# A change to a kernel

A Trainium2 kernel in raw Bass. Each change is traced through the code before it is run; then its result is given, and at the end why.

## The inputs

From the reference program:

~~~python
kernel_name = 'mk_adaln_attn_ffn_d1_seqx_r4_f3e687'
~~~

The reference program's inputs, by name, type and shape:

~~~text
x: float32 [4, 512, 512]
fside_BxSxS_0: float32 [4, 512, 512]
cond_512: float32 [4, 128]
L0_cond_w: float32 [512]
L0_cond_u: float32 [512]
L0_attn_Wq: float32 [512, 2048]
L0_attn_Wk: float32 [512, 2048]
L0_attn_Wv: float32 [512, 2048]
L0_attn_Wo: float32 [2048, 512]
L0_attn_betas: float32 [1, 16, 1, 128]
L0_cond2_w: float32 [512]
L0_cond2_u: float32 [512]
L0_ffn_W1: float32 [2048, 512]
L0_ffn_W2: float32 [512, 2048]
L0_ffn_W3: float32 [2048, 512]
~~~

## The kernel

This version passes the check below. Parts that the changes do not touch are left out, as marked.

~~~python
from contextlib import ExitStack
import concourse.bass as bass
from concourse import mybir
F32 = mybir.dt.float32
F32R = mybir.dt.float32r
ALU = mybir.AluOpType
ACT = mybir.ActivationFunctionType
AX_X = mybir.AxisListType.X
P = 128
NB = 4
T = 512
C = 512
NC = C // P
H = 16
SEG = 128
NSEG = T // SEG
NG = 8
NN = NB * NG
HID = 2048
SCALE = float(P) ** -0.5
RSQ = float(HID) ** -0.5
NEG = -3.0e38
# ... lines 23 to 30 left out
    def wait_ge(self, sem, value):
        if value > self.past.get(sem.name, 0):
            self.past[sem.name] = value
            self.e.wait_ge(sem, value)
def seg(s):
    return slice(SEG * s, SEG * s + SEG)
TILES = [(i, b, c) for i, b, cs in ((0, 0, (0, 1, 2, 3)), (0, 1, (0, 1, 2, 3)), (1, 0, (0, 1, 2, 3)),
                                    (0, 2, (0, 1, 2, 3)), (1, 1, (0, 1)), (0, 3, (0, 1, 2, 3)), (1, 1, (2, 3)),
                                    (1, 2, (0, 1, 2, 3)), (1, 3, (0, 1, 2, 3))) for c in cs]
NT = len(TILES)
NA = 24
# ... lines 42 to 51 left out
for _i in range(8):
    for name, cost in HADAMARD:
        if name != "mult":
            STEPS.append((name, _i, cost))
        elif _i > 0:
            if _i == 2:
                STEPS += [(z, 0, c) for z, c in MODULATE[1:]]
            STEPS.append((name, _i - 1, cost))
            if _i == 1:
                STEPS.append(MODULATE[0][:1] + (0, 0))
STEPS += [("mult", 7, 300)] + [(name, 1, cost) for name, cost in MODULATE]
# ... lines 63 to 68 stand in the diff
def shared_out():
# ... lines 70 to 76 stand in the diff
                if name == "mult" and not gate:
                    break
                if name == "zload" and (n < NN - 1 if i == 1 else n < NN - NG):
# ... lines 80 to 95 left out
FROOM = (1400, 1400, 1900, 1900)
LAST_ROOM = (3500, 3500, 3500, 3500)
def shared_out_ffn():
    upto, at, left = {}, 0, 0
    for u in range(17):
        for k in range(4):
            left = min(left, 0) + (FROOM if u else LAST_ROOM)[k]
            while at < len(FSTEPS) and left > 0:
                left -= FSTEPS[at][2]
                at += 1
            upto[u, k] = at
# ... lines 107 to 116 stand in the diff
        if n + 1 < NN:
            stream += [("k", n + 1), ("q", n + 1)]
    stream += [("1", 0), ("3", 0)] + [("o", 8 * 7 + i) for i in range(8)] + [("2", 0)]
    for g in range(1, 2 * NG):
        stream += [("1", g), ("3", g), ("2", g)]
# ... lines 122 to 127 stand in the diff
    last = {}
    for i in range(NW):
        while STREAM[i][0] in "o2" and last.get(at % NRING) in (PLACE["1", 0], PLACE["3", 0]):
            at += 1
        slot.append(at % NRING)
        before.append(last.get(at % NRING, -1))
        last[at % NRING] = i
# ... lines 135 to 148 stand in the diff
SPLIT = [i for i in range(NW) if not again(i)]
NS = len(SPLIT)
# ... lines 151 to 159 left out
def adaln_attn_ffn(nc, xT_d, fT_d, cond_d, wu_d, wq_d, wk_d, wv_d, wo_d, betas_d,
                   w1_d, w3_d, w2_d, ident_d, mask_d, had_d, out_d):
    beta_s = nc.dram_tensor("beta_s", [2, H, P], F32).ap()
# ... lines 163 to 165 left out
    high_s = {k: nc.dram_tensor(f"high_{k}", [8, P, 1024], F32).ap() for k in "vkqo"}
    low_s = {k: nc.dram_tensor(f"low_{k}", [8, P, 1024], F32).ap() for k in "vkqo"}
    weights_d = {"q": wq_d, "k": wk_d, "v": wv_d, "o": wo_d, "1": w1_d, "3": w3_d}
    with ExitStack() as ctx:
        def sb(stack, name, shape, dt=F32):
            return stack.enter_context(nc.sbuf_tensor(name, shape, dt))
        def sems(names):
            return [ctx.enter_context(nc.semaphore(n)) for n in names.split()]
        G = [ctx.enter_context(nc.psum_tensor(f"psG{i}", [P, 512], F32)) for i in range(2)]
        X = [ctx.enter_context(nc.psum_tensor(f"psX{i}", [P, 512], F32)) for i in range(2)]
        Y = [ctx.enter_context(nc.psum_tensor(f"psY{i}", [P, 512], F32)) for i in range(2)]
        Z = [ctx.enter_context(nc.psum_tensor(f"psZ{i}", [P, 512], F32)) for i in range(2)]
        yh = [sb(ctx, f"yh{i}", [P, NC, T], F32R) for i in range(2)]
# ... lines 179 to 181 left out
        yl = [sb(ctx, f"yl{i}", [P, NC, T], F32R) for i in range(2)]
# ... lines 183 to 190 left out
        ends = sb(ctx, "ends", [P, 2, NB, 2, NC])
        last = sb(ctx, "last", [P, 2])
# ... lines 193 to 195 left out
        kx = [sb(two, f"kx{i}", [P, T]) for i in range(2)]
        EK, EKV, EU, EUV, NF, DF, ER, OY = (
            sb(two, n, [P, T]) for n in ("EK", "EKV", "EU", "EUV", "NF", "DF", "ER", "OY"))
# ... lines 199 to 201 left out
        three = ExitStack()
# ... lines 203 to 211 left out
        hh = [sb(ctx, "hh0", [P, 2, T], F32R)]
        hl = [sb(ctx, "hl0", [P, 2, T], F32R)]
# ... lines 214 to 219 stand in the diff
        kT = sb(one, "kT", [P, 2, T])
        sq = sb(one, "sq", [P, 2, T])
# ... lines 222 to 224 left out
        S = sb(one, "S", [P, 2, T])
# ... lines 226 to 233 left out
        etmp = [sb(one, f"etmp{i}", [P, T]) for i in range(2)]
        ident = sb(one, "ident", [P, P])
        mask = sb(one, "mask", [P, P])
# ... lines 237 to 244 left out
        kx2 = [sb(ctx, f"kx2{i}", [P, T]) for i in range(2)]
        EK2, EKV2, EU2, EUV2, NF2, DF2, OY2, NBK2, DBK2 = (
            sb(ctx, n, [P, T]) for n in ("EK2", "EKV2", "EU2", "EUV2", "NF2", "DF2", "OY2", "NBK2", "DBK2"))
# ... lines 248 to 253 left out
        d_cb, d_wu, d_bt, d_id, d_mk, d_om, d_be, d_had, d_ho = sems(
            "d_cb d_wu d_bt d_id d_mk d_om d_be d_had d_ho")
        d_b = sems("d_b0 d_b1")
        d_h = sems("d_h0 d_h1")
# ... lines 258 to 263 stand in the diff
        d_back = sems("d_back0 d_back1 d_back2 d_back3 d_back4 d_back5")
        d_xb = sems("d_xb0 d_xb1 d_xb2 d_xb3")
        d_x1 = sems("d_x10 d_x11 d_x12 d_x13")
        d_rs = sems("d_rs0 d_rs1 d_rs2 d_rs3")
        d_z1, d_zr = sems("d_z1 d_zr")
# ... lines 269 to 282 stand in the diff
        def ring(i):
            return wh[SLOT[i]], wl[SLOT[i]]
# ... lines 285 to 289 left out
        def wait_split(w, i):
            if again(i):
                w.wait_ge(d_back[SLOT[i]], 32 * fetches(SLOT[i], i + 1))
                return
            if by_scalar(i):
                w.wait_ge(a_wh, HI_A[i + 1])
            else:
                w.wait_ge(p_wh, HI_P[i + 1])
            wait_low(w, i, 1)
# ... lines 299 to 318 left out
        def halves(i, half):
            s = stage[(2 * SPLIT_NO[i] + half) % NSTAGE]
            hi, lo = ring(i)
# ... lines 322 to 327 left out
        sets = [(NF[:, :], DF[:, :], NBK[:, :], DBK[:, :], EU[:, :], EUV[:, :]),
                (qT[:, 0, :], qT[:, 1, :], sq[:, 0, :], sq[:, 1, :], kT[:, 0, :], kT[:, 1, :])]
        ers = [ER[:, :], etmp[0][:, :], etmp[1][:, :], pT[:, 0, :]]
# ... lines 331 to 343 stand in the diff
            return ers[t] if t < 4 else ER[:, :]
        def er_count(t):
            return sum(1 for f in FIRSTS if f <= t)
# ... lines 347 to 353 stand in the diff
        def bank_of(u, k):
            return [X[0], X[1], G[0], G[1]][k]
# ... lines 356 to 367 left out
        def tensor(e):
            w = Passed(e)
            def three(out, lh, ll, rh, rl, first, last, check=False):
                e.matmul(out, lh, rh, start=first, stop=False, skip_group_check=check)
                e.matmul(out, lh, rl, start=False, stop=False, skip_group_check=check)
                return e.matmul(out, ll, rh, start=False, stop=last, skip_group_check=check)
            def wait_y(b):
# ... lines 375 to 399 stand in the diff
                b, i = n // NG, PLACE["v", n]
                hi, lo = ring(i)
                if part == 0:
                    wait_split(w, i)
                    wait_y(b)
                    w.wait_ge(a_qm, 2 * (n - 1) + half + 1)
                rows = slice(256 * half + 128 * part, 256 * half + 128 * part + 128)
                for c in range(NC):
                    cols = slice(256 * c, 256 * c + 256)
# ... lines 409 to 412 left out
            def kq_part(n, kind, j, part):
                b, i = n // NG, PLACE[kind, n]
                hi, lo = ring(i)
                if part == 0:
                    wait_split(w, i)
                    if kind == "q":
# ... lines 419 to 428 stand in the diff
                              c == 0, c == NC - 1)
                if part == 1:
                    m.then_inc(pe_k if kind == "k" else pe_q, 1)
            def wo(m, dc):
# ... lines 433 to 441 left out
                for half in range(2):
                    at = PLACE["o", 8 * m + 2 * dc + half]
                    hi, lo = ring(at)
                    wait_split(w, at)
                    for r in range(8):
                        cols = slice(128 * r, 128 * r + 128)
# ... lines 448 to 450 left out
            def turn_k(n):
                w.wait_ge(d_id, 16)
                for j in range(2):
                    w.wait_ge(v_sk, 2 * n + j + 1)
                    if n == 0:
                        w.wait_ge(a_qm, j + 1)
                    else:
                        w.wait_ge(a_pt, 2 * (n - 1) + j + 1)
                    for s in range(3):
                        m = e.transpose(Y[j][:, seg(s)], sk[:, j, seg(s)], ident[:, :])
# ... lines 461 to 467 stand in the diff
                    else:
                        w.wait_ge(v_jn, 8 * (n - 1) + 7 + j)
                    for s in range(NSEG):
                        m = e.matmul(X[j][:, seg(s)], qT[:, j, seg(s)], kT[:, j, seg(s)], start=True, stop=True)
# ... lines 472 to 539 left out
            def up(u, j, kind, bank):
                g, b = ffn[u]
                i = PLACE[kind, g]
                hi, lo = ring(i)
# ... lines 544 to 629 left out
            for u in range(1, NU + 1):
# ... lines 631 to 641 left out
                hi, lo = ring(i)
# ... lines 643 to 646 left out
                for dc in range(NC):
# ... lines 648 to 652 left out
                    for j in range(2):
                        cols = slice(512 * j + 128 * dc, 512 * j + 128 * dc + 128)
# ... lines 655 to 657 left out
        def vector(e):
            w = Passed(e)
            at = [4 * 0]
# ... lines 661 to 669 stand in the diff
            def mu(t):
# ... lines 671 to 677 stand in the diff
                e.tensor_scalar(set_of(t)[4], kx_of(t)[:, :], ucut[:, i, c:c + 1], None,
                                ALU.min).then_inc(v_mu, 1)
            def scan(t, name):
                i, b, c = TILES[t]
                d = dec[:, b, i, c:c + 1]
                db = d.to_broadcast([P, T])
                nf, df, nbk, dbk, eu, euv = set_of(t)
                gn, end = gain[:, b, i, c:c + 1], ends[:, 0, b, i, c:c + 1]
# ... lines 686 to 693 left out
                elif name == "di":
                    w.wait_ge(v_df, t + 1)
                    w.wait_ge(v_c, 14)
                    w.wait_ge(v_db, t)
                    e.tensor_scalar(last[:, 0:1], df[:, T - 1:T], end, None, ALU.mult).then_inc(v_di, 1)
                elif name == "ni":
                    w.wait_ge(v_nf, t + 1)
# ... lines 701 to 711 stand in the diff
                    mn(after(t))
                elif name == "mu":
                    mu(after(t))
                elif name == "n2":
                    w.wait_ge(v_nb, t + 1)
# ... lines 717 to 792 left out
            def low_o(m):
                i = PLACE["o", m]
                for half in range(2):
                    hi, lo, raw = halves(i, half)
# ... lines 797 to 822 left out
            def recalled(n, s):
                lo = 0 if s < 3 else 1
# ... lines 825 to 841 left out
            def join(n, s):
                for j in range(2):
# ... lines 844 to 848 left out
                    else:
                        w.wait_ge(v_t2, 6 * n + 2 * (s - 1) + j + 1)
                        e.scalar_tensor_tensor(pT[:, j, seg(s)], X[j][:, seg(s)], st[:, 3, j, s:s + 1],
                                               t2[:, j, s - 1, :], ALU.mult, ALU.add).then_inc(v_jn, 1)
            def low_att(n):
# ... lines 854 to 864 stand in the diff
                else:
                    w.wait_ge(pe_am, 6 * (n - 1) + 4 + j + 1)
                e.scalar_tensor_tensor(dst[:, j, :], src[:, j, :], 1.0, etmp[j][:, :], ALU.add,
                                       ALU.max).then_inc(v_sk if kind == "k" else v_sq, 1)
# ... lines 869 to 904 left out
            def gains():
# ... lines 906 to 910 left out
                e.tensor_scalar(flat[1], flat[0], -1.0, 1.0, ALU.mult, ALU.add).then_inc(v_c, 1)
                w.wait_ge(v_c, 11)
                e.scalar_tensor_tensor(flat[1], flat[0], 1.0, flat[1], ALU.add, ALU.mult).then_inc(v_c, 1)
                w.wait_ge(v_c, 12)
# ... lines 915 to 965 stand in the diff
                maxima(n, 0)
                maxima(n, 1)
                sigma(n, "q", 0)
# ... lines 969 to 1026 left out
            for u in range(1, NU + 1):
# ... lines 1028 to 1033 left out
                for dc in range(NC):
                    w.wait_ge(pe_2, 4 * (u - 1) + dc + 1)
                    w.wait_ge(d_x[b], 16)
                    w.wait_ge(v_x, 4 * (u - 3) + dc + 1)
                    e.tensor_tensor(x[:, b % 2, dc, :], x[:, b % 2, dc, :], downs[dc][:, :], ALU.add).then_inc(v_x, 1)
# ... lines 1039 to 1045 stand in the diff
                w.wait_ge(a_yh, er_count(t - 1))
                w.wait_ge(p_yl, er_count(t - 1))
            elif t - 1 < NA:
# ... lines 1049 to 1051 left out
        def scalar(e):
# ... lines 1053 to 1055 left out
            def split_hi(upto):
                while split[0] < min(upto, NW):
                    i = split[0]
                    split[0] += 1
                    if again(i) or not by_scalar(i):
                        continue
                    wait_used(w, BEFORE[i])
                    for half in range(2):
                        L = 2 * SPLIT_NO[i] + half
                        hi, lo, raw = halves(i, half)
                        w.wait_ge(d_w[L % NSTAGE], 16 * (L // NSTAGE + 1))
                        e.activation(hi, raw, ACT.Copy).then_inc(a_wh, 1)
            def exp_k(t):
                if t < NT:
                    w.wait_ge(v_mn, t + 1)
                    e.activation(ek_of(t)[:, :], ek_of(t)[:, :], ACT.Exp).then_inc(a_ek, 1)
            def exp_u(t):
                if t < NT:
                    i, b, c = TILES[t]
                    eu = set_of(t)[4]
                    w.wait_ge(v_mu, t + 1)
                    e.activation(eu, eu, ACT.Exp, bias=wu[:, 2 * i + 1, c:c + 1]).then_inc(a_eu, 1)
            def exp_r(t):
                if TILES[t][0] == 0:
                    sem, value = er_sem(t)
                    w.wait_ge(sem, value)
                    e.activation(er_of(t), er_of(t), ACT.Exp, scale=-1.0).then_inc(a_er, 1)
# ... lines 1083 to 1090 stand in the diff
                    if t >= NA:
                        wait_attention(w)
                    e.dma_start(kx_of(t)[:, :], fT_d[b, :, c, :]).then_inc(d_kx[t % 2], 16)
            def load_r(t):
                after = [f for f in FIRSTS if f > t]
                if TILES[t][0] == 0 and after and t > 2:
                    _, b, c = TILES[after[0]]
                    w.wait_ge(v_d3, t + 1)
                    e.dma_start(ER[:, :], xT_d[b, :, c, :]).then_inc(d_er[0], 16)
            def high_y(t):
                i, b, c = TILES[t]
                if i == 0:
# ... lines 1103 to 1109 stand in the diff
                    e.activation(had[:, :], hadf[:, :], ACT.Copy).then_inc(a_had, 1)
                w.wait_ge(v_lv, 8 * i + 8)
                w.wait_ge(pe_h, 2 * i)
                e.activation(HH[:, :], HA[i % 2][:, :], ACT.Copy).then_inc(a_h, 1)
# ... lines 1114 to 1161 left out
            def behind_ffn(u, k):
                for name, t, _ in FSTEPS[late[0]:FUPTO.get((u, k), late[0])]:
# ... lines 1164 to 1173 left out
                    elif name == "zh":
                        w.wait_ge(v_zt, 4 * b + c + 1)
                        w.wait_ge(v_xb, 32)
                        w.wait_ge(d_x1[3], 64)
                        e.activation(zh[b][:, c, :], ZS[t % 2][:, :], ACT.Copy).then_inc(a_zh, 1)
                late[0] = FUPTO.get((u, k), late[0])
            late = [0]
# ... lines 1181 to 1198 stand in the diff
                w.wait_ge(p_vs, 2 * (n - 1))
                e.activation(v[n % 2][:, 2 * h:2 * h + 2, :, 0:P],
                             (G if n > 1 else Z)[h][:, :].rearrange("p (t h d) -> p t h d", t=2, h=2),
                             ACT.Copy).then_inc(a_v, 1)
# ... lines 1203 to 1208 left out
            def exp_s(n, j):
                w.wait_ge(v_mx, 2 * n + j + 1)
                w.wait_ge(v_rd, n)
                for s in range(NSEG):
                    m = e.activation(S[:, j, seg(s)], S[:, j, seg(s)], ACT.Exp, bias=st[:, 1, j, s:s + 1],
                                     scale=SCALE, accum_out=st[:, 2, j, s:s + 1])
                m.then_inc(a_p, 1)
            def copy_pt(n):
                for j in range(2):
                    w.wait_ge(pe_pt, 2 * n + j + 1)
                    w.wait_ge(pe_at, 2 * (n - 1) + j + 1)
                    e.activation(pT[:, j, :], Y[j][:, :], ACT.Copy).then_inc(a_pt, 1)
            def high_att(n):
                for j in range(2):
# ... lines 1223 to 1228 stand in the diff
                g = n % NG
                w.wait_ge(d_b[0], 16)
                w.wait_ge(v_t2, 6 * n)
                e.dma_start(bet[:, :], beta_s[0, 2 * g:2 * g + 2, :].rearrange("(o h) d -> o (h d)", o=1).to_broadcast(
                    [P, 256])).then_inc(d_be, 16)
            def load_ombeta(n):
                g = n % NG
                w.wait_ge(d_b[1], 16)
                w.wait_ge(p_vs, 2 * n)
                e.dma_start(omb[:, :], beta_s[1, 2 * g:2 * g + 2, :].rearrange("(o h) d -> o (h d)", o=1).to_broadcast(
                    [P, 256])).then_inc(d_om, 16)
# ... lines 1240 to 1257 left out
            w.wait_ge(a_c, 1)
            e.activation(dec0[:, :, :], dec0[:, :, :], ACT.Exp, scale=-1.0).then_inc(a_c, 1)
            w.wait_ge(v_c, 1)
            e.activation(tf[:, 1, :], tf[:, 0, :], ACT.Exp, scale=-1.0).then_inc(a_c, 1)
            exp_k(0)
# ... lines 1263 to 1303 stand in the diff
                here = PLACE["v", nx] if more else PLACE["1", 0]
                if n > 0:
                    copy_kq(n, "q", 1, G[1])
# ... lines 1307 to 1388 left out
        def gpsimd(e):
# ... lines 1390 to 1392 left out
            def split_w(upto):
                while split[0] < min(upto, NW):
                    i = split[0]
                    split[0] += 1
                    if again(i) or by_vector(i):
                        continue
                    wait_used(w, BEFORE[i])
                    for half in range(2):
                        L = 2 * SPLIT_NO[i] + half
                        hi, lo, raw = halves(i, half)
                        w.wait_ge(d_w[L % NSTAGE], 16 * (L // NSTAGE + 1))
                        if by_scalar(i):
                            w.wait_ge(a_wh, HI_A[i] + half + 1)
                        else:
                            e.tensor_scalar(hi, raw, 1.0, 0.0, ALU.mult, ALU.add).then_inc(p_wh, 1)
                            w.wait_ge(p_wh, HI_P[i] + half + 1)
                        e.tensor_tensor(lo, raw, hi, ALU.subtract).then_inc(p_wl, 1)
# ... lines 1410 to 1416 stand in the diff
                    w.wait_ge(a_eu, t + 1)
                    w.wait_ge(v_n2, t if t >= 4 else t - 1)
                    eu, ev = set_of(t)[4:6]
                    e.tensor_tensor(ev, eu, kx_of(t)[:, :], ALU.mult).then_inc(p_euv, 1)
            def one_more(t):
                if TILES[t][0] == 0:
                    er = er_of(t)
                    w.wait_ge(a_er, er_count(t))
                    e.tensor_scalar(er, er, 1.0, 1.0, ALU.mult, ALU.add).then_inc(p_er, 1)
            def low_y(t):
# ... lines 1427 to 1433 stand in the diff
            def behind(n, k):
                for name, i, _ in STEPS[at[0]:UPTO[n, k]]:
# ... lines 1436 to 1454 left out
            def scale_v(n):
                for j in range(2):
                    if n == 0:
                        w.wait_ge(v_v, 2)
                    else:
                        w.wait_ge(a_v, 2 * n)
                    w.wait_ge(d_om, 16 * (n + 1))
                    w.wait_ge(pe_pv, 2 * n)
                    e.tensor_tensor(vs[:, :, j, :], v[n % 2][:, :, j, 0:P],
                                    omb[:, 128 * j:128 * j + 128].rearrange("p (a d) -> p a d", a=1).to_broadcast(
                                        [P, NSEG, P]), ALU.mult).then_inc(p_vs, 1)
            def low_h(u, j):
# ... lines 1467 to 1491 stand in the diff
                here = PLACE["v", nx] if more else PLACE["1", 0]
                behind(n, 0)
                split_w(here + 3)
# ... lines 1495 to 1534 left out
        def sync(e):
# ... lines 1536 to 1556 left out
            def load_w(upto):
                while load[0] < min(upto, NW):
                    i = load[0]
                    load[0] += 1
                    if not again(i):
                        load_half(i, 0)
# ... lines 1563 to 1569 stand in the diff
                    e.dma_start(hi[:, :].bitcast(F32), high_s[kind][m % 8]).then_inc(d_back[SLOT[i]], 16)
                    e.dma_start(lo[:, :].bitcast(F32), low_s[kind][m % 8]).then_inc(d_back[SLOT[i]], 16)
            def keep(upto):
                while save[0] < min(upto, NW):
                    i = save[0]
                    save[0] += 1
                    if kept(i):
                        kind, m = STREAM[i]
                        wait_split(w, i)
                        hi, lo = ring(i)
                        e.dma_start(high_s[kind][m % 8], hi[:, :].bitcast(F32)).then_inc(d_keep[SLOT[i]], 16)
                        e.dma_start(low_s[kind][m % 8], lo[:, :].bitcast(F32)).then_inc(d_keep[SLOT[i]], 16)
# ... lines 1582 to 1609 left out
                    e.dma_start(xb[:, dc, :], xT_d[b, :, dc, :]).then_inc(d_xb[b], 16)
            e.dma_start(cb, cond_d.to_broadcast([P, NB * P])).then_inc(d_cb, 16)
# ... lines 1612 to 1630 stand in the diff
                here = PLACE["v", nx] if more else PLACE["1", 0]
                behind(n, 0)
                keep(here + 2)
# ... lines 1634 to 1725 left out
    ident = np.eye(P, dtype=np.float32)
    mask = np.where(np.tril(np.ones((P, P), bool)), np.float32(0), np.float32(NEG)).astype(np.float32)
# ... lines 1728 to 1749 left out
~~~

## The check

Each version is built for the chip and then run in the instruction-level simulator with its race detector on. The run must end, and the outputs must be finite and agree with the reference within bounds. A version can fail by a data race, a semaphore race, a deadlock, NaN or inf, wrong values, a read of memory that it has not written, or a refusal by the build. The simulator fills memory that was never written with NaN and refuses most reads of bytes that still belong to an earlier tile. The race detector takes semaphore waits and drains, with what follows from them, as order. Queue order serves between TensorE's matmuls and transposes, except in the row-tile case below; on another engine it does not order a compute instruction's write after an earlier compute instruction's read, whatever the distance. It also counts as data races, when nothing orders them, two engines on one PSUM bank and 32-partition quadrant, reads included; two matmuls from different row tiles of one tiling mode into one bank and quadrant; and two Pool instructions in which different Q7 cores both read or both write the same 16 partitions, the cores being counted from each operand's start partition. A wait on an engine's compute instruction covers its earlier compute instructions. Most reads of SBUF or PSUM bytes last written under another tensor's name are refused, padding included.

## Change 1, to the kernel above

~~~diff
--- before.py
+++ after.py
@@ -63,6 +63,7 @@
 NSLOT = 8
 ROOM = (700, 1000, 1000, 1400, 900, 700, 900, 1000)
 BURST_ROOM = (700, 900, 2200, 4500, 3600, 4800, 2900, 4400)
+FIRST_ROOM = (0, 0, 0, 0, 900, 700, 900, 1000)
 FIRST_BURST_ROOM = (700, 900, 2200, 4500, 2200, 600, 2900, 4400)
 def is_burst(n):
     return n % 4 == 0 and n > 0
@@ -70,7 +71,8 @@
     upto, at, left = {}, 0, 0
     for n in range(NN):
         for k in range(NSLOT):
-            left = min(left, 0) + (FIRST_BURST_ROOM if n == 4 else BURST_ROOM if is_burst(n) else ROOM)[k]
+            left = min(left, 0) + (FIRST_ROOM if n == 0 else FIRST_BURST_ROOM if n == 4 else
+                                   BURST_ROOM if is_burst(n) else ROOM)[k]
             gate = k in (1, 2, 3)
             while at < len(STEPS) and left > 0:
                 name, i, cost = STEPS[at]
@@ -107,10 +109,11 @@
     assert at == len(FSTEPS)
     return upto
 FUPTO = shared_out_ffn()
+RAW = [("k", 0), ("v", 0), ("q", 0), ("v", 1)]
 def weight_stream():
-    stream = [("v", 0), ("k", 0), ("q", 0)]
+    stream = []
     for n in range(NN):
-        if n + 1 < NN:
+        if 0 < n < NN - 1:
             stream.append(("v", n + 1))
         if is_burst(n):
             stream += [("o", 8 * (n // 4 - 1) + i) for i in range(8)]
@@ -122,6 +125,7 @@
     return stream
 STREAM = weight_stream()
 PLACE = {x: i for i, x in enumerate(STREAM)}
+PLACE["v", 1] = -1
 NW = len(STREAM)
 def places():
     slot, before, at = [], [], 0
@@ -135,14 +139,18 @@
         at += 1
     return slot, before
 SLOT, BEFORE = places()
+def first_of(kind, m):
+    if kind == "o":
+        return PLACE["o", m % 8 + (8 if m % 8 >= 4 else 0)]
+    return PLACE[kind, m % 8 + (8 if (kind, m % 8) in RAW else 0)]
 def kept(i):
     kind, m = STREAM[i]
-    return kind in "vkq" and m < 8 or kind == "o" and (m < 4 or 12 <= m < 16)
+    return kind in "vkqo" and first_of(kind, m) == i
 def again(i):
     kind, m = STREAM[i]
-    return kind in "vkq" and m >= 8 or kind == "o" and m >= 8 and not kept(i)
+    return kind in "vkqo" and first_of(kind, m) < i
 def by_scalar(i):
-    return STREAM[i][0] in "ovk132" or i < 3
+    return STREAM[i][0] in "ovk132"
 def by_vector(i):
     kind, m = STREAM[i]
     return kind == "o" and 4 <= m < 8
@@ -214,6 +222,13 @@
         sb(ctx, "pad", [P, 512])
         one = ExitStack()
         xb = sb(one, "xb", [P, NC, T])
+        begin = ExitStack()
+        wr = [sb(begin, f"wr{i}", [P, 1024]) for i in range(4)]
+        oys = [sb(begin, f"oys{i}", [P, T]) for i in range(4)]
+        kxb = [sb(begin, f"kxb{i}", [P, T]) for i in range(2)]
+        EKb = sb(begin, "EKb", [P, T])
+        EKVb = sb(begin, "EKVb", [P, T])
+        begin.close()
         ah = sb(one, "ah", [P, 16, 256], F32R)
         al = sb(one, "al", [P, 16, 256], F32R)
         qT = sb(one, "qT", [P, 2, T])
@@ -258,6 +273,8 @@
         d_o = sems("d_o0 d_o1")
         d_zs = sems("d_zs0 d_zs1")
         d_kx = sems("d_kx0 d_kx1")
+        d_kb = sems("d_kb0 d_kb1")
+        d_wr = sems("d_wr0 d_wr1 d_wr2 d_wr3")
         d_er = sems("d_er0 d_er1 d_er2 d_er3")
         d_w = sems("d_w0 d_w1 d_w2 d_w3")
         d_keep = sems("d_keep0 d_keep1 d_keep2 d_keep3 d_keep4 d_keep5")
@@ -269,14 +286,15 @@
         d_x = sems("d_xx0 d_xx1 d_xx2 d_xx3")
         pe_kt, pe_s, pe_u, pe_am, pe_pt, pe_pv, pe_at = sems("pe_kt pe_s pe_u pe_am pe_pt pe_pv pe_at")
         pe_v, pe_k, pe_q, pe_o, pe_h, pe_1, pe_3, pe_2 = sems("pe_v pe_k pe_q pe_o pe_h pe_1 pe_3 pe_2")
-        a_c, a_bt, a_ek, a_eu, a_er, a_e1, a_yh, a_wh = sems("a_c a_bt a_ek a_eu a_er a_e1 a_yh a_wh")
+        a_c, a_bt, a_ek, a_eu, a_er, a_e1, a_di, a_ni, a_yh, a_wh = sems(
+            "a_c a_bt a_ek a_eu a_er a_e1 a_di a_ni a_yh a_wh")
         a_kn, a_p, a_v, a_kc, a_km, a_ke, a_qc, a_qm, a_qe, a_pt, a_at = sems(
             "a_kn a_p a_v a_kc a_km a_ke a_qc a_qm a_qe a_pt a_at")
         a_had, a_h, a_ho, a_zs, a_zh, a_f, a_hh = sems("a_had a_h a_ho a_zs a_zh a_f a_hh")
         v_c, v_bt, v_one, v_mn, v_mu, v_nf, v_nb, v_df, v_db, v_ni, v_n2, v_di, v_d2, v_d3, v_rc, v_oy, v_wl = sems(
             "v_c v_bt v_one v_mn v_mu v_nf v_nb v_df v_db v_ni v_n2 v_di v_d2 v_d3 v_rc v_oy v_wl")
-        v_mr, v_mx, v_mem, v_rz, v_dl, v_t2, v_rd, v_jn, v_al, v_sk, v_sq, v_v, v_xb = sems(
-            "v_mr v_mx v_mem v_rz v_dl v_t2 v_rd v_jn v_al v_sk v_sq v_v v_xb")
+        v_mr, v_mx, v_mem, v_rz, v_dl, v_t2, v_rd, v_jn, v_al, v_sk, v_sq, v_v, v_kc, v_xb = sems(
+            "v_mr v_mx v_mem v_rz v_dl v_t2 v_rd v_jn v_al v_sk v_sq v_v v_kc v_xb")
         v_lv, v_hl, v_zt, v_zl, v_f1, v_f3, v_x = sems("v_lv v_hl v_zt v_zl v_f1 v_f3 v_x")
         p_wh, p_wl, p_ekv, p_euv, p_er, p_yl, p_vs, p_zl, p_hl = sems(
             "p_wh p_wl p_ekv p_euv p_er p_yl p_vs p_zl p_hl")
@@ -331,13 +349,28 @@
         def set_of(t):
             return set2 if t >= NA else sets[t % 2 if t < 4 else 0]
         def ek_of(t):
-            return EK2 if t >= NA else EK
+            return EK2 if t >= NA else EKb if t in (1, 3) else EK
         def ekv_of(t):
-            return EKV2 if t >= NA else EKV
+            return EKV2 if t >= NA else EKVb if t in (1, 3) else EKV
         def kx_of(t):
-            return (kx2 if t >= NA else kx)[t % 2]
+            return (kx2 if t >= NA else kxb if t in (2, 3) else kx)[t % 2]
+        def wait_kx(w, t):
+            if t in (2, 3):
+                w.wait_ge(d_kb[t % 2], 16)
+            else:
+                w.wait_ge(d_kx[t % 2], 16 * max(t // 2, 1))
         def oy_of(t):
-            return OY2 if t >= NA else OY
+            return OY2 if t >= NA else oys[t] if t < 4 else OY
+        def wait_kc(w, n, j):
+            if n == 0:
+                w.wait_ge(v_kc, j + 1)
+            else:
+                w.wait_ge(a_kc, 2 * n + j - 1)
+        def wait_begin(w):
+            w.wait_ge(a_yh, 4)
+            w.wait_ge(p_yl, 4)
+            w.wait_ge(v_oy, 4)
+            w.wait_ge(pe_v, 4)
         def after(t):
             return t + 1 if t + 1 != NA else NT
         def er_of(t):
@@ -347,7 +380,9 @@
         def er_sem(t):
             return (d_er[t], 16) if t < 4 else (d_er[0], 16 * (er_count(t) - 3))
         cb = S[:, 0, :]
-        bt = S[0:H, 1, 0:P]
+        bt, br, bo = (S[:, 1, 16 * i:16 * i + 16] for i in range(3))
+        def spread(a):
+            return a.rearrange("h (a b) -> (h a) b", b=16)
         ffn = [(NG * half + g, b) for half in range(2) for g in range(NG) for b in (2 * half, 2 * half + 1)]
         NU = len(ffn)
         downs = [Y[0], Y[1], Z[0], Z[1]]
@@ -375,25 +410,24 @@
                 w.wait_ge(a_yh, 4 * b + 4)
                 w.wait_ge(p_yl, 4 * b + 4)
             def chunk(c):
-                for i, j in ((1, 0), (1, 1), (0, 0), (0, 1), (2, 0), (2, 1), (3, 0), (3, 1)):
-                    kind = STREAM[i][0]
-                    hi, lo = ring(i)
-                    wait_split(w, i)
-                    w.wait_ge(a_yh, c + 1)
-                    w.wait_ge(p_yl, c + 1)
+                w.wait_ge(v_oy, c + 1)
+                for i, j in ((0, 0), (0, 1), (2, 0), (2, 1), (1, 0), (1, 1), (3, 0), (3, 1)):
+                    kind, n = RAW[i]
+                    w.wait_ge(d_wr[i], 16)
                     if kind == "v":
-                        bank = (G if i == 0 else Z)[j]
+                        if c == NC - 2:
+                            w.wait_ge(v_d3, NC)
                         for p in range(2):
                             rows = slice(256 * j + 128 * p, 256 * j + 128 * p + 128)
-                            cols = slice(256 * c, 256 * c + 256)
-                            m = three(bank[:, 256 * p:256 * p + 256], yh[0][:, c, rows], yl[0][:, c, rows],
-                                      hi[:, cols], lo[:, cols], c == 0 and p == 0, c == NC - 1, True)
+                            m = e.matmul((G if n == 0 else Z)[j][:, 256 * p:256 * p + 256], oys[c][:, rows],
+                                         wr[i][:, 256 * c:256 * c + 256], start=c == 0 and p == 0, stop=c == NC - 1,
+                                         skip_group_check=True)
                         if c == NC - 1:
                             m.then_inc(pe_v, 1)
                     else:
                         cols = slice(256 * c + 128 * j, 256 * c + 128 * j + 128)
-                        m = three((X if kind == "k" else Y)[j][:, :], hi[:, cols], lo[:, cols], yh[0][:, c, :],
-                                  yl[0][:, c, :], c == 0, c == NC - 1, True)
+                        m = e.matmul((X if kind == "k" else Y)[j][:, :], wr[i][:, cols], oys[c][:, :],
+                                     start=c == 0, stop=c == NC - 1, skip_group_check=True)
                         if c == NC - 1:
                             m.then_inc(pe_k if kind == "k" else pe_q, 1)
             def v_part(n, half, part):
@@ -419,10 +453,11 @@
                         w.wait_ge(a_km, 2 * n + j + 1)
                     elif is_burst(n - 1):
                         w.wait_ge(v_xb, 4 * ((n - 1) // 4 - 1) + j + 3)
-                    else:
+                    elif n > 1:
                         w.wait_ge(a_v, 2 * n + j - 1)
                     if n == 1:
                         w.wait_ge(v_v, j + 1)
+                        wait_y(0)
                 for c in (0, 1) if part == 0 else (2, 3):
                     cols = slice(256 * c + 128 * j, 256 * c + 128 * j + 128)
                     m = three(G[j][:, :], hi[:, cols], lo[:, cols], yh[b % 2][:, c, :], yl[b % 2][:, c, :],
@@ -461,7 +496,7 @@
                     m.then_inc(pe_kt, 1)
             def scores(n):
                 for j in range(2):
-                    w.wait_ge(a_kc, 2 * n + j + 1)
+                    wait_kc(w, n, j)
                     w.wait_ge(a_qc, 2 * n + j + 1)
                     if n == 0:
                         w.wait_ge(a_km, j + 1)
@@ -661,9 +696,9 @@
             def mn(t):
                 if t >= NT:
                     return
-                w.wait_ge(d_kx[t % 2], 16 * (t // 2 + 1))
-                w.wait_ge(v_df, t)
-                w.wait_ge(p_ekv, t)
+                wait_kx(w, t)
+                w.wait_ge(v_df, t if t >= 4 else t - 1)
+                w.wait_ge(p_ekv, t if t >= 4 else t - 1)
                 if t == NA:
                     wait_attention(w)
                 e.tensor_scalar(ek_of(t)[:, :], kx_of(t)[:, :], 30.0, None, ALU.min).then_inc(v_mn, 1)
@@ -671,7 +706,7 @@
                 if t >= NT:
                     return
                 i, b, c = TILES[t]
-                w.wait_ge(d_kx[t % 2], 16 * (t // 2 + 1))
+                wait_kx(w, t)
                 w.wait_ge(v_c, 6)
                 w.wait_ge(v_n2, t if t >= 4 else t - 1)
                 w.wait_ge(v_d2, t if t >= 4 else t - 1)
@@ -701,11 +736,18 @@
                     w.wait_ge(v_nb, t)
                     e.tensor_scalar(last[:, 1:2], nf[:, T - 1:T], end, None, ALU.mult).then_inc(v_ni, 1)
                 elif name == "db":
-                    w.wait_ge(v_di, t + 1)
+                    if t < 4:
+                        w.wait_ge(a_di, t + 1)
+                    else:
+                        w.wait_ge(v_di, t - 3)
+                    w.wait_ge(v_oy, t - 1 if t < 4 else t)
                     e.tensor_tensor_scan(dbk[:, ::-1], db, df[:, ::-1], last[:, 0:1], ALU.mult,
                                          ALU.add).then_inc(v_db, 1)
                 elif name == "nb":
-                    w.wait_ge(v_ni, t + 1)
+                    if t < 4:
+                        w.wait_ge(a_ni, t + 1)
+                    else:
+                        w.wait_ge(v_ni, t - 3)
                     e.tensor_tensor_scan(nbk[:, ::-1], db, nf[:, ::-1], last[:, 1:2], ALU.mult,
                                          ALU.add).then_inc(v_nb, 1)
                 elif name == "mn":
@@ -854,11 +896,16 @@
                 for j in range(2):
                     h = 2 * (n % 4) + j
                     w.wait_ge(a_at, 2 * n + j + 1)
+                    if n == 0:
+                        wait_begin(w)
                     e.tensor_tensor(al[:, :, 32 * h:32 * h + 32], Y[j][:, :].rearrange("p (s j) -> p j s", j=16),
                                     ah[:, :, 32 * h:32 * h + 32], ALU.subtract).then_inc(v_al, 1)
             def sigma(n, kind, j):
                 src, dst = (kT, sk) if kind == "k" else (qT, sq)
-                w.wait_ge(a_kc if kind == "k" else a_qc, 2 * n + j + 1)
+                if kind == "k":
+                    wait_kc(w, n, j)
+                else:
+                    w.wait_ge(a_qc, 2 * n + j + 1)
                 w.wait_ge(a_ke if kind == "k" else a_qe, 2 * n + j + 1)
                 if kind == "k":
                     w.wait_ge(pe_am, 6 * (n - 1) + 2 + j + 1)
@@ -915,51 +962,46 @@
                 e.reciprocal(flat[3], flat[1]).then_inc(v_c, 1)
                 w.wait_ge(v_c, 13)
                 e.tensor_tensor(flat[2], flat[0], flat[3], ALU.mult).then_inc(v_c, 1)
-            HEAD = ("di", "db", "mn", "ni", "nb", "d2", "n2", "mu")
-            TAIL = ("d3", "rc0", "rc1", "rc2", "rc3", "oy")
-            scan(0, "df")
+            def first_tile(t):
+                scan(t, "df")
+                if t < 3:
+                    mn(t + 1)
+                scan(t, "nf")
+                scan(t, "db")
+                if t < 3:
+                    mu(t + 1)
+                for name in ("nb", "d2", "n2", "d3", "rc0", "rc1", "rc2", "rc3", "oy"):
+                    scan(t, name)
             mu(0)
             gains()
-            scan(0, "nf")
-            for name in HEAD:
-                scan(0, name)
-            scan(1, "df")
-            scan(1, "nf")
-            for name in HEAD:
-                scan(1, name)
-            for name in TAIL:
-                scan(0, name)
-            scan(2, "df")
-            scan(2, "nf")
-            for name in HEAD:
-                scan(2, name)
+            first_tile(0)
             w.wait_ge(a_bt, 1)
             e.tensor_scalar_add(bt, bt, 1.0).then_inc(v_bt, 1)
             w.wait_ge(v_bt, 1)
-            e.reciprocal(S[0:H, 1, P:2 * P], bt).then_inc(v_bt, 1)
+            e.reciprocal(br, bt).then_inc(v_bt, 1)
             w.wait_ge(v_bt, 2)
-            e.tensor_scalar(S[0:H, 1, 2 * P:3 * P], S[0:H, 1, P:2 * P], -1.0, 1.0, ALU.mult, ALU.add).then_inc(v_bt, 1)
+            e.tensor_scalar(bo, br, -1.0, 1.0, ALU.mult, ALU.add).then_inc(v_bt, 1)
+            first_tile(1)
+            first_tile(2)
+            first_tile(3)
             for t in v:
                 e.memset(t[:, :, :, P:P + 1], 1.0)
             e.memset(mem0[:, 0:P], 0.0)
             e.memset(mem0[:, P:P + 1], 1.0 / P)
             e.memset(delta[:, :, P:P + 1], 1.0).then_inc(v_one, 1)
-            for name in TAIL:
-                scan(1, name)
-            scan(3, "df")
-            scan(3, "nf")
-            for name in HEAD:
-                scan(3, name)
-            for name in TAIL:
-                scan(2, name)
-            for name in TAIL:
-                scan(3, name)
+            mn(4)
+            mu(4)
+            def keys(j):
+                w.wait_ge(pe_k, j + 1)
+                e.tensor_copy(kT[:, j, :], X[j][:, :]).then_inc(v_kc, 1)
+            keys(0)
+            keys(1)
+            sigma(0, "k", 0)
+            sigma(0, "k", 1)
             for h in range(2):
                 w.wait_ge(pe_v, h + 1)
                 e.tensor_copy(v[0][:, 2 * h:2 * h + 2, :, 0:P],
                               G[h][:, :].rearrange("p (t h d) -> p t h d", t=2, h=2)).then_inc(v_v, 1)
-            sigma(0, "k", 0)
-            sigma(0, "k", 1)
             for n in range(NN):
                 nx = n + 1
                 more = nx < NN
@@ -1039,7 +1081,7 @@
                     if dc % 2 == 1:
                         behind_ffn(u, 2 + dc // 2)
         def wait_oy_free(w, t):
-            if t == 0:
+            if t <= 4:
                 return
             i, b, c = TILES[t - 1]
             if i == 0:
@@ -1083,8 +1125,19 @@
                     if t < 4:
                         w.wait_ge(a_er, t + 1)
                         e.activation(er_of(t), er_of(t), ACT.Identity, bias=1.0).then_inc(a_e1, 1)
+            def ends_of(t):
+                i, b, c = TILES[t]
+                nf, df = set_of(t)[0:2]
+                end = ends[:, 0, b, i, c:c + 1]
+                w.wait_ge(v_c, 14)
+                w.wait_ge(v_df, t + 1)
+                w.wait_ge(v_db, t)
+                e.activation(last[:, 0:1], df[:, T - 1:T], ACT.Copy, scale=end).then_inc(a_di, 1)
+                w.wait_ge(v_nf, t + 1)
+                w.wait_ge(v_nb, t)
+                e.activation(last[:, 1:2], nf[:, T - 1:T], ACT.Copy, scale=end).then_inc(a_ni, 1)
             def load_k(t):
-                if 2 <= t < NT:
+                if 4 <= t < NT:
                     _, b, c = TILES[t]
                     w.wait_ge(p_ekv, t - 1)
                     w.wait_ge(p_euv, t - 1)
@@ -1103,7 +1156,7 @@
                     w.wait_ge(v_oy, t + 1)
                     if b >= 2:
                         w.wait_ge(pe_q, 2 * NG * (b - 1))
-                    e.activation(yh[b % 2][:, c, :], OY[:, :], ACT.Copy).then_inc(a_yh, 1)
+                    e.activation(yh[b % 2][:, c, :], oy_of(t)[:, :], ACT.Copy).then_inc(a_yh, 1)
             def high_w2(i):
                 if i == 0:
                     w.wait_ge(d_had, 16)
@@ -1181,18 +1234,23 @@
             def copy_kq(n, kind, j, bank):
                 w.wait_ge(pe_k if kind == "k" else pe_q, 2 * n + j + 1)
                 w.wait_ge(pe_s, 2 * (n - 1) + j + 1)
+                if n == 0:
+                    w.wait_ge(v_oy, 4)
                 e.activation((kT if kind == "k" else qT)[:, j, :], bank[:, :], ACT.Copy).then_inc(
                     a_kc if kind == "k" else a_qc, 1)
             def exp_kq(n, kind, j, bank):
+                relu_kq(n, kind, j, bank)
+                w.wait_ge(a_km if kind == "k" else a_qm, 2 * n + j + 1)
+                e.activation(etmp[j][:, :], etmp[j][:, :], ACT.Exp, scale=-1.0).then_inc(
+                    a_ke if kind == "k" else a_qe, 1)
+            def relu_kq(n, kind, j, bank):
+                w.wait_ge(pe_k if kind == "k" else pe_q, 2 * n + j + 1)
                 if kind == "k":
                     w.wait_ge(v_sq, 2 * (n - 1) + j + 1)
                 else:
                     w.wait_ge(v_sk, 2 * n + j + 1)
                 e.activation(etmp[j][:, :], bank[:, :], ACT.Relu, scale=-1.0).then_inc(
                     a_km if kind == "k" else a_qm, 1)
-                w.wait_ge(a_km if kind == "k" else a_qm, 2 * n + j + 1)
-                e.activation(etmp[j][:, :], etmp[j][:, :], ACT.Exp, scale=-1.0).then_inc(
-                    a_ke if kind == "k" else a_qe, 1)
             def copy_v(n, h):
                 w.wait_ge(pe_v, 2 * n + h + 1)
                 w.wait_ge(pe_u, 6 * (n - 2) + 6)
@@ -1223,6 +1281,8 @@
                     h = 2 * (n % 4) + j
                     w.wait_ge(pe_at, 2 * n + j + 1)
                     w.wait_ge(pe_o, 8 * (n // 4))
+                    if n == 0:
+                        wait_begin(w)
                     e.activation(ah[:, :, 32 * h:32 * h + 32], Y[j][:, :].rearrange("p (s j) -> p j s", j=16),
                                  ACT.Copy).then_inc(a_at, 1)
             def load_beta(n):
@@ -1263,41 +1323,32 @@
             exp_u(0)
             w.wait_ge(d_bt, 16)
             e.activation(bt, bt, ACT.Exp, scale=-1.0).then_inc(a_bt, 1)
-            exp_r(0)
-            exp_k(1)
-            load_k(2)
-            exp_u(1)
-            exp_r(1)
-            exp_k(2)
-            load_k(3)
-            exp_u(2)
+            for t in range(4):
+                ends_of(t)
+                exp_k(t + 1 if t < 3 else NT)
+                exp_r(t)
+                if t > 0:
+                    high_y(t - 1)
+                exp_u(t + 1 if t < 3 else NT)
+                if t == 1:
+                    load_ombeta(0)
+                    load_beta(0)
+                if t > 1:
+                    load_k(t + 2)
+            load_r(3)
             split_hi(1)
-            high_y(0)
-            exp_r(2)
-            split_hi(2)
-            exp_k(3)
-            load_k(4)
-            exp_u(3)
-            split_hi(4)
-            high_y(1)
-            exp_r(3)
+            high_y(3)
             exp_k(4)
-            load_k(5)
             exp_u(4)
-            high_y(2)
-            load_ombeta(0)
-            load_beta(0)
-            load_r(3)
-            high_y(3)
             for j in range(2):
-                copy_kq(0, "k", j, X[j])
                 exp_kq(0, "k", j, X[j])
             for j in range(2):
                 copy_kq(0, "q", j, Y[j])
+            for j in range(2):
                 exp_kq(0, "q", j, Y[j])
             copy_v(1, 0)
             copy_v(1, 1)
-            split_hi(5)
+            split_hi(2)
             for n in range(NN):
                 nx, burst = n + 1, is_burst(n)
                 more = nx < NN
@@ -1410,7 +1461,9 @@
             def ekv(t):
                 if t < NT:
                     w.wait_ge(a_ek, t + 1)
-                    w.wait_ge(v_nf, t)
+                    w.wait_ge(v_nf, t if t >= 4 else t - 1)
+                    if t < 4:
+                        w.wait_ge(v_d3, t)
                     e.tensor_tensor(ekv_of(t)[:, :], ek_of(t)[:, :], kx_of(t)[:, :], ALU.mult).then_inc(p_ekv, 1)
             def euv(t):
                 if t < NT:
@@ -1427,7 +1480,7 @@
                 i, b, c = TILES[t]
                 if i == 0:
                     w.wait_ge(a_yh, er_count(t))
-                    e.tensor_tensor(yl[b % 2][:, c, :], OY[:, :], yh[b % 2][:, c, :], ALU.subtract).then_inc(p_yl, 1)
+                    e.tensor_tensor(yl[b % 2][:, c, :], oy_of(t)[:, :], yh[b % 2][:, c, :], ALU.subtract).then_inc(p_yl, 1)
             def z_low(b, c):
                 w.wait_ge(a_zh, 4 * b + c + 1)
                 e.tensor_tensor(zl[b][:, c, :], z_raw(b, c), zh[b][:, c, :], ALU.subtract).then_inc(p_zl, 1)
@@ -1467,25 +1520,19 @@
                 k = 2 * u + j
                 w.wait_ge(a_hh, k + 1)
                 e.tensor_tensor(hl[u % 2][:, j, :], hid(k)[:, :], hh[u % 2][:, j, :], ALU.subtract).then_inc(p_hl, 1)
-            ekv(0)
-            euv(0)
-            ekv(1)
-            euv(1)
-            ekv(2)
-            euv(2)
+            for t in range(4):
+                ekv(t)
+                euv(t)
+            w.wait_ge(v_d3, 4)
+            low_y(0)
+            low_y(1)
+            low_y(2)
             split_w(1)
-            low_y(0)
+            low_y(3)
+            ekv(4)
+            euv(4)
+            scale_v(0)
             split_w(2)
-            ekv(3)
-            euv(3)
-            split_w(4)
-            low_y(1)
-            ekv(4)
-            low_y(2)
-            euv(4)
-            low_y(3)
-            scale_v(0)
-            split_w(5)
             for n in range(NN):
                 nx, burst = n + 1, is_burst(n)
                 more = nx < NN
@@ -1563,7 +1610,7 @@
                         load_half(i, 1)
                         continue
                     kind, m = STREAM[i]
-                    first = PLACE[kind, m % 8 + (8 if kind == "o" and m % 8 >= 4 else 0)]
+                    first = first_of(kind, m)
                     w.wait_ge(d_keep[SLOT[first]], 32 * saves(SLOT[first], first + 1))
                     wait_used(w, BEFORE[i])
                     hi, lo = ring(i)
@@ -1612,19 +1659,29 @@
             e.dma_start(wu[:, :, :], wu_d).then_inc(d_wu, 16)
             for t in range(2):
                 e.dma_start(kx[t][:, :], fT_d[0, :, t, :]).then_inc(d_kx[t], 16)
-            e.dma_start(bt, betas_d).then_inc(d_bt, 16)
-            for c in range(NC):
+            e.dma_start(bt, spread(betas_d)).then_inc(d_bt, 16)
+            def gate_of(c):
                 e.dma_start(ers[c], xT_d[0, :, c, :]).then_inc(d_er[c], 16)
+            def raw_weights(i):
+                kind, m = RAW[i]
+                e.dma_start(wr[i][:, :], weights_d[kind][m].rearrange("p a d -> p (a d)")).then_inc(d_wr[i], 16)
+            gate_of(0)
+            raw_weights(0)
+            e.dma_start(kxb[0][:, :], fT_d[0, :, 2, :]).then_inc(d_kb[0], 16)
+            gate_of(1)
+            raw_weights(2)
+            raw_weights(1)
+            e.dma_start(kxb[1][:, :], fT_d[0, :, 3, :]).then_inc(d_kb[1], 16)
+            raw_weights(3)
+            gate_of(2)
+            gate_of(3)
+            e.dma_start(ident[:, :], ident_d).then_inc(d_id, 16)
+            e.dma_start(mask[:, :], mask_d).then_inc(d_mk, 16)
+            w.wait_ge(v_bt, 3)
+            e.dma_start(spread(beta_s[0]), br).then_inc(d_b[0], 16)
+            e.dma_start(spread(beta_s[1]), bo).then_inc(d_b[1], 16)
             load_w(2)
             e.dma_start(xb[:, :, :], xT_d[0]).then_inc(d_xb[0], 16)
-            e.dma_start(ident[:, :], ident_d).then_inc(d_id, 16)
-            e.dma_start(mask[:, :], mask_d).then_inc(d_mk, 16)
-            load_w(4)
-            w.wait_ge(v_bt, 3)
-            e.dma_start(beta_s[0], S[0:H, 1, P:2 * P]).then_inc(d_b[0], 16)
-            e.dma_start(beta_s[1], S[0:H, 1, 2 * P:3 * P]).then_inc(d_b[1], 16)
-            load_w(6)
-            keep(3)
             for n in range(NN):
                 nx, burst = n + 1, is_burst(n)
                 more = nx < NN
~~~

### Trace

1. The hunks in order.
   - Scheduling: `FIRST_ROOM` gives step n=0 less room.
   - Stream: `RAW` removes k0, v0, q0, v1 from `STREAM`; `PLACE["v",1] = -1`; `first_of`, `kept`, `again` and `by_scalar` are reworked.
   - SBUF: the `begin` stack adds `wr`, `oys`, `kxb`, `EKb`, `EKVb`, then closes before `ah` and `al`.
   - Semaphores: new `d_kb`, `d_wr`, `a_di`, `a_ni`, `v_kc`.
   - Helpers: the `*_of` selectors, `wait_kx`, `wait_kc`, `wait_begin`; `bt/br/bo` become [128,16] pieces of `S[:,1]`.
   - TensorE: `chunk` runs single fp32 matmuls on `wr` and `oys`; `kq_part` waits move.
   - VectorE: `mn`, `mu`, `db`, `nb`, `low_att`, `sigma`, `first_tile`, and `keys(j)` copying X[j] to kT.
   - ScalarE: `ends_of`, `load_k`, `copy_kq`, `exp_kq` split through `relu_kq`, and a new prologue.
   - Pool and sync: new prologues, with `load_w(6)` and `keep(3)` gone.

2. The `begin` bytes per partition: `wr` 4·4096 = 16384, `oys` 4·2048 = 8192, `kxb` 4096, `EKb` and `EKVb` 2048 each, 32768 in all. `ah` and `al` are 16·256·4 = 16384 each, also 32768. So `wr` lies under `ah` and the rest under `al`; qT is untouched. Can `high_att(0)` overwrite `wr` early? `wait_begin` asks `pe_v` ≥ 4, and v1 with j=1 is the last matmul of chunk(3), so every TensorE read is done. `p_yl` ≥ 4 covers Pool's `euv(3)` and earlier. That closes the aliasing.

3. Stream numbers: old v1, k1, q1, v2 were 3, 4, 5, 6; the new values are −1, 0, 1, 2, a uniform shift by 4. For k, m=8: `first_of` gives PLACE["k",8], so it is kept; m=16 gives the same place, which is smaller, so it is fetched again. For o, m=4: `first_of` is PLACE["o",12], so neither kept nor again; m=12 is kept, as before. The body of `load_half` is left out, so its index for m=8 cannot be read. `load_w(2)` fills L=0..3 for `split_w(2)`; entry 1 (q1) is now Pool's own. Consistent.

4. The tile pipeline. `mn(2)` writes EK: it waits `v_df` ≥ 1 and `p_ekv` ≥ 1, so tile 0's readers are done. `ekv(2)` rewrites EKV after `v_nf` ≥ 1. `kxb` is awaited by `d_kb` ≥ 16. For t=4, kx[0] needs 16·2 = 32: one sync load plus `load_k(4)`. For t=6 it needs 48, the third load. All counts agree.

5. `last` moves to ScalarE for t<4. `ends_of(t)` waits `v_db` ≥ t and `v_nb` ≥ t before overwriting, and `db` waits `a_di` ≥ t+1. Tile 4 waits `v_di` ≥ 1, its first increment. Does a circle exist? For t=1: `nf(1)` needs `ekv(1)`, which needs `a_ek` 2 and `v_d3` 1; `exp_k(1)` runs after `ends_of(0)`, and `d3(0)` needs only `exp_r(0)`, `exp_u(0)` and earlier work. The chain moves forward. `load_beta(0)` waits `d_b`, which follows `v_bt` = 3, issued on VectorE before `first_tile(1)`. No cycle.

6. OY: `oys[t]` serves tiles 0..3, and tile 4 writes OY for the first time, so the return at t ≤ 4 is sound. `spread` merges h stride 128 and a stride 16 × 8 into 128 rows of 16 elements, which matches `br` and `bo`.

7. Chunk banks: k0 in X, q0 in Y, v0 in G, v1 in Z. For v, only c=0 with p=0 starts; p=1 finds its bits cleared by that start and overwrites, the `first_mm` rule of the Trainium skill's PSUM page. `pe_k` reaches 1 after X[0] at c=3 and 2 after X[1].

8. Who now reads X? VectorE: `keys(j)` does `w.wait_ge(pe_k, j + 1)` then `e.tensor_copy(kT[:, j, :], X[j][:, :])`, incrementing `v_kc`. kT was tile 3's EU and EUV; `pe_k` follows `v_oy` = 4, so that write is safe. ScalarE: the prologue calls `exp_kq(0, "k", j, X[j])`, whose `relu_kq` waits `pe_k` ≥ j+1 and `v_sq` ≥ 2·(−1)+j+1 ≤ 0, then runs `e.activation(etmp[j][:, :], bank[:, :], ACT.Relu, scale=-1.0)`. Before the change both reads of X[j] stood on ScalarE, as `copy_kq` then `exp_kq`.

9. Does anything order these two reads of X[0]? `relu_kq` has no `v_kc` wait. `keys` has no `a_km` or `a_ke` wait. Earlier on ScalarE, `exp_u(4)` waits `v_mu` ≥ 5, which is `mu(4)`, just ahead of `keys(0)` on VectorE, so it does not cover the copy. Earlier on VectorE, `mu(4)` waits for a load, not for the Relu. The only common event is `pe_k` = 1, which releases both. For X[1], ScalarE's previous Exp waits only its own `a_km`, and VectorE's previous instruction is `keys(0)`; again only `pe_k` = 2 is shared. `sigma(0,"k",0)` waits `a_ke`, but it comes after both copies.

10. Are two reads harmless? The Trainium skill's PSUM page says ScalarE and VectorE reading one bank and quadrant together raise `PSUM_COLLISION` and can return wrong data, reads against reads included, and the check counts this as a data race. Both accesses cover all 128 partitions of the whole bank.

11. The remaining places. `scores(0)` overwrites X[j] after `v_kc` and `a_km`, both readers. `kq_part(1)` overwrites G[j] after `v_v`, and dropping `a_v` there loses nothing, since `copy_v(1)` reads Z. `etmp`, once a gate tile, is rewritten after `pe_k`, hence after `v_oy` = 4.

12. Forecast: spaces, counts and waits hold elsewhere in the printed lines. The read of X[0] by `keys(0)` and by the first Relu is unordered on every schedule, so a PSUM bank conflict should be reported, ahead of any wrong value.

Verdict before the run: it fails with a data race (chance of passing: 7 in 100).

### Result

The version failed with a data race.

~~~text
PsumBankConflict: PSUM bank conflict (core 0): Activation READ(psX0) and the earlier DVE READ(psX0) both use PSUM bank 2, partitions 0-31, and nothing orders them: the earlier instruction is DVE instruction #81 and engine Activation is only synchronized with DVE instructions through #80.
Prior Instruction I-10858 : DVE TensorCopy wait:S[pe_k]>=1 out=[dt.float32@kT_set:[[1024, 128], [1, 512]]] in=[dt.float32@psX0_set:[[512, 128], [1, 512]]]  update:S[v_kc]++1
Current Instruction I-15943 : ACT Activation wait:S[pe_k]>=1 out=[dt.float32@etmp0_set:[[512, 128], [1, 512]]] in=[dt.float32@psX0_set:[[512, 128], [1, 512]], 0, -1, 0] func=ActivationFunctionType.Relu  update:S[a_km]++1
~~~

## Trying a fix

Step 9 found this fault. The earlier DVE TensorCopy is `keys(0)`, instruction #81; #80, the last that Activation is synchronized with, is `mu(4)`. The current Relu is `relu_kq(0, "k", 0, X[0])`. It needs `v_kc`; X[1] needs the same.

~~~diff
--- before.py
+++ after.py
@@ -1245,4 +1245,6 @@
                     a_ke if kind == "k" else a_qe, 1)
             def relu_kq(n, kind, j, bank):
+                if kind == "k" and n == 0:
+                    w.wait_ge(v_kc, j + 1)
                 w.wait_ge(pe_k if kind == "k" else pe_q, 2 * n + j + 1)
                 if kind == "k":
~~~

Each first Relu now follows the copy of its own X bank, for j=0 and j=1. No circle arises: both `keys` calls wait only for `pe_k`, and they stand before `sigma(0, "k", 0)`, the first instruction that needs `a_ke`. The patch adds no increment and no space. The risk is a second fault hidden behind this one in the loop, whose lines are largely left out, such as a shifted stream count. Chance of passing: 77 in 100.

The patched version deadlocked.

~~~text
DeadlockException: Deadlock detected!
simulate(): machine quiescent with 25 timeline(s) still parked — deadlock:
  core 0 I-14767: parked on SemWait { wait: SyncWait { sync_type: semaphore, id: 204, ant_name: Some("a_f"), wait_mode: sem_ge_imm, wait_value: Some(1), wait_reg: None }, receive_overhead_ns: 7 }
  core 0 I-14769: parked on DeviceAcquire { device: Engine { engine: DVE, component: WAIT_STAGE }, role: OTHER, parts: DeviceParts { mask: 65535, mode: 0 } }
  core 0 I-18255: parked on SemWait { wait: SyncWait { sync_type: semaphore, id: 108, ant_name: Some("d_ho"), wait_mode: sem_ge_imm, wait_value: Some(128), wait_reg: None }, receive_overhead_ns: 8 }
  core 0 I-18257: parked on DeviceAcquire { device: Engine { engine: Activation, component: WAIT_STAGE }, role: OTHER, parts: DeviceParts { mask: 65535, mode: 0 } }
[cut]
~~~

### A second try, on top of the first

The X bank conflict is gone; a fault that it hid now shows. DVE parks on `a_f` ≥ 1 and Activation on `d_ho` ≥ 128, likely eight Hadamard stores of 16, so the last store likely never lands; the other parked timelines are cut. `STEPS` ends with `("mult", 7, 300)`, which `shared_out` admits only in slots 1 to 3. `ROOM` sums to 7600, `FIRST_ROOM` to 3500: the change lost 4100 of room. Likely, that pushes `mult` 7 past its last gate at n=31, or too late. A repair has to give the room back before n=1. Slots 4 to 7 of n=0 can take it: 2000+1700+1900+2000 = 7600. The first four slots stay empty, as the change wants.

~~~diff
--- before.py
+++ after.py
@@ -64,5 +64,5 @@
 ROOM = (700, 1000, 1000, 1400, 900, 700, 900, 1000)
 BURST_ROOM = (700, 900, 2200, 4500, 3600, 4800, 2900, 4400)
-FIRST_ROOM = (0, 0, 0, 0, 900, 700, 900, 1000)
+FIRST_ROOM = (0, 0, 0, 0, 2000, 1700, 1900, 2000)
 FIRST_BURST_ROOM = (700, 900, 2200, 4500, 2200, 600, 2900, 4400)
 def is_burst(n):
~~~

Only a debt is carried between slots, so with equal room over n=0, and no gate met there, the schedule from n=1 on equals that of the passing kernel, and so does its tail. New is only that more steps fall into slots 4 to 7 of n=0; burst slots hold up to 4800. The main risk is that the missing store has another cause in left-out lines, or that a later fault follows. Chance of passing: 72 in 100.

The patched version passed the check.

The pass confirms that the `v_kc` wait closes the conflict and that the lost room caused the deadlock; the patched version was not run on a chip. Whether `mult` 7 was dropped or only came too late stays a guess at left-out lines. `STEPS` does not end with `mult` 7, as the second try says: the `MODULATE` entries for 1 follow it. That no gate is met in n=0, on which the equal schedule rests, depends on left-out lines too, and the pass does not show that the room had to come back before n=1. The patch cures both faults. It puts each first Relu behind its copy, and gives up the smaller total for n=0, though its slots 0 to 3 stay empty.

## Why change 1 failed

The deciding rule is that two engines' accesses to one PSUM bank and quadrant must be ordered, reads included; the Trainium skill's PSUM page and the check's own terms agree on it. Before the change both reads stood on ScalarE, so two engines never met there.

The second fault was a matter of the schedule. `shared_out` hands out steps against room, and `left = min(left, 0)` carries a debt forward but never a surplus, so room taken from n=0 delays the steps after it until a stop at a gate absorbs the delay. The list has to reach its last gated step while a gated slot remains, and early enough for what waits on it. Before the change, n=0 had the full `ROOM`.

A run on the chip could go wrong: the page reports `PSUM_COLLISION` and mostly wrong data for reads that overlap. Whether these two overlap in time was not run.

The trace in hindsight. The forecast was right about the first fault, with the right pair. Step 9 decided it by the shared release and the missing tie between the two engines; step 10 supplied the rule for two reads.

Step 12 went too far: it let the counts and waits of the other printed lines stand, yet a deadlock lay behind the conflict. Step 1 noted that `FIRST_ROOM` gives n=0 less room, but no step added up the loss or asked whether the last steps still find their slots. Step 5 looked for a circle only in the prologue.

To carry over. When one of two accesses to a PSUM bank and quadrant, reads included, moves to another engine, check that the two are ordered by a wait, directly or through other waits; for two reads, a shared wait on the matmul that filled the bank releases both at once. When a schedule loses room, add up the loss and check that its last steps still find a slot.
